# A change to a kernel

A Trainium2 kernel in raw Bass. Each change is traced through the code before it is run; then its result is given, and at the end why.

## The inputs

The reference program's inputs, by name, type and shape:

~~~text
x: float32 [2, 1024, 256]
ctx_1024: float32 [2, 64, 256]
L0_xattn_Wq: float32 [256, 256]
L0_xattn_bq: float32 [256]
L0_xattn_Wk: float32 [256, 256]
L0_xattn_bk: float32 [256]
L0_xattn_Wv: float32 [256, 256]
L0_xattn_bv: float32 [256]
L0_ffn_Wq: float32 [256, 512]
L0_ffn_Wkv: float32 [256, 1024]
L0_ffn_Ws: float32 [256, 8]
L0_ffn_Wo: float32 [8, 64, 256]
L0_ffn_bo: float32 [8, 256]
~~~

## The kernel

This version passes the check below. Parts that the changes do not touch are left out, as marked.

~~~python
from contextlib import ExitStack
import concourse.bass as bass
from concourse import mybir
P = 128
F32 = mybir.dt.float32
F32R = mybir.dt.float32r
ALU = mybir.AluOpType
ACT = mybir.ActivationFunctionType
AX = mybir.AxisListType
LN_EPS = 1e-5
TOP_K = 3
def build(nc, x, ctx_in, wq1, bq1, wk1, bk1, wv1, bv1, wq2, wkv2, ws2, wo2, bo2, out):
    B, T, C = x.shape
    KEYS = ctx_in.shape[1]
    H, DH, _ = wo2.shape
    HD = H * DH
    CC = C // P
    NT = T // P
    G = B * NT
    U = B * H
    SCALE = float(DH) ** -0.5
    HALF = 512
    NH = T // HALF
    ONES = DH
    VLO = DH + 2
# ... lines 26 to 39 stand in the diff
        def sem(name):
            sem_names[name] = top.enter_context(nc.semaphore(name))
            return sem_names[name]
        def sb(name, shape, dt=F32, stack=top):
            return stack.enter_context(nc.sbuf_tensor(name, shape, dt))
        ident = sb("ident", [P, P])
        ones_row = sb("ones_row", [1, P])
        zero = sb("zero", [P, 1])
        wqk_raw = sb("wqk_raw", [P, CC, P])
# ... lines 49 to 56 stand in the diff
        v_raw = sb("v_raw", [P, NT, DH])
        v_st = [sb(f"v_st{b}", [P, NT, VW], F32R) for b in range(B)]
        row_max = sb("row_max", [P, B, NT])
        neg_max = sb("neg_max", [NT, 2, P], F32R)
        den = sb("den", [WR, WL])
        rden = sb("rden", [WR, WL])
        gate = sb("gate", [WR, WL])
        weight = sb("weight", [WR, WL])
        def overlay(*stages):
            widest, got = 0, []
            for named in stages:
                size = sum(w * 4 for _, w in ((n, _width(s)) for n, s, _ in named))
                widest = max(widest, size)
                with ExitStack() as own:
                    got.append([sb(n, s, d, own) for n, s, d in named])
            sb(f"room{len(rooms)}", [P, widest // 4])
# ... lines 73 to 80 left out
        (wv_raw, wv_hi, wv_lo), stacks1 = overlay(
            [("wv_raw", [P, CC, HD], F32), ("wv_hi", [P, CC, HD], F32R), ("wv_lo", [P, CC, HD], F32R)],
            [(f"{n}1", [P, T], F32R) for n in ("kk", "qq", "k1", "qm")])
        kk, qq, k1, qm = zip(stacks0, stacks1)
        (xT_hi, xT_lo), (wo_raw, wo_hi, wo_lo, base0) = overlay(
            [("xT_hi", [P, CC, B * T], F32R), ("xT_lo", [P, CC, B * T], F32R)],
            [("wo_raw", [P, H, C], F32), ("wo_hi", [P, H, C], F32R), ("wo_lo", [P, H, C], F32R),
# ... lines 88 to 98 stand in the diff
             ("wvT", [P, CC, C], F32), ("kT1", [P, CC, P], F32), ("foldT", [P, CC, P], F32),
             ("fold_b", [1, P], F32), ("v1", [P, B, 2, C], F32),
             ("prob1", [P, B, NT * KEYS], F32), ("probT", [P, B, NT * KEYS], F32), ("bk_sb", [1, C], F32),
             ("bq_sb", [1, C], F32), ("bq_col", [P, CC], F32), ("bv_sb", [1, C], F32), ("bo_raw", [P, C], F32), ("bo_hi", [P, C], F32R),
             ("bo_lo", [P, C], F32R),
             ("shift", [P, G], F32),
# ... lines 105 to 111 stand in the diff
            [("base1", [P, NT, C], F32)])
        STAGES = 4
        v_stage = xnT[:, :, :].rearrange("p c n -> p (c n)").rearrange("p (s h t d) -> p s h t d", s=STAGES, h=H, t=2)
        psS = top.enter_context(nc.psum_tensor("psS", [P, 2, T], F32))
        psM = top.enter_context(nc.psum_tensor("psM", [P, T], F32))
        psO = top.enter_context(nc.psum_tensor("psO", [P, T], F32))
        def bank(n):
            return psS[:, n // 2, (n % 2) * HALF:(n % 2 + 1) * HALF]
        def pair_bank(g):
            r = g // 2 % 4
            whole = bank(2 + r) if r < 2 else psO[:, (r - 2) * HALF:(r - 1) * HALF]
            return whole[:, g % 2 * C:(g % 2 + 1) * C]
        def final_half(g):
            if g < NT:
                return psM[:, (g % 2) * HALF:(g % 2) * HALF + C]
            banks = (bank(0), bank(1), bank(2), bank(3), psO[:, 0:HALF], psO[:, HALF:2 * HALF], psM[:, 0:HALF], psM[:, HALF:2 * HALF])
            return banks[g - NT][:, 0:C]
# ... lines 129 to 140 left out
        xn_done = sem("xn_done")
        shift_done = sem("shift_done")
        xn2_done = sem("xn2_done")
# ... lines 144 to 161 left out
        out1_done = sem("out1_done")
        x1_done = sem("x1_done")
        wv_split = sem("wv_split")
        v_done = sem("v_done")
        v_kept = sem("v_kept")
        v_stored = [sem(f"v_stored{i}") for i in range(STAGES)]
        ws_split = sem("ws_split")
        logits_done = sem("logits_done")
        logits_kept = sem("logits_kept")
        v1_spread = sem("v1_spread")
# ... lines 172 to 178 stand in the diff
        gate_exp = sem("gate_exp")
        gate_step = sem("gate_step")
        gate_turned = sem("gate_turned")
        gate_kept = sem("gate_kept")
        gate_stored = sem("gate_stored")
        bias_done = sem("bias_done")
        base_done = sem("base_done")
# ... lines 186 to 188 left out
        qk_hi_kept = sem("qk_hi_kept")
        qk_lo_kept = sem("qk_lo_kept")
# ... lines 191 to 219 left out
        proj_done = sem("proj_done")
        final_done = sem("final_done")
        out_stored = sem("out_stored")
        x_tiles = x.rearrange("b (t p) c -> p (b t) c", p=P)
# ... lines 224 to 230 stand in the diff
        @block.sync
        def _(sp):
            for i in range(4):
                w = G // 4
# ... lines 235 to 241 left out
            sp.dma_start(ws_raw[:, :, :], ws2.rearrange("(cc p) h -> p cc h", p=P)).then_inc(small_landed, 16)
            sp.wait_ge(bo_cleared, 1)
            for row in (0, 32):
                sp.dma_start(bo_raw[row:row + H, :], bo2).then_inc(small_landed, 16)
# ... lines 246 to 251 left out
            def stack_pairs(v, b):
                if isinstance(v, int) and v < B:
                    sp.wait_ge(stacks_cleared[b], 1)
                    sp.wait_ge(qk_lo_kept, v + 1)
                else:
                    sp.wait_ge(stacks_free, v - 1)
                hi, lo = qk_hi[b], qk_lo[b]
                for dst, src in ((kk[b][0:DH, :], hi[DH:P, :]), (kk[b][DH:P, :], hi[DH:P, :]),
                                 (qq[b][0:DH, :], hi[0:DH, :]), (qq[b][DH:P, :], lo[0:DH, :])):
                    sp.dma_start(dst.bitcast(F32), src.bitcast(F32)).then_inc(pairs_set, 16)
            def stack_rest(b):
                for dst, src in ((k1[b][0:DH, :], qk_lo[b][DH:P, :]), (qm[b][0:DH, :], qk_hi[b][0:DH, :])):
                    sp.dma_start(dst.bitcast(F32), src.bitcast(F32)).then_inc(rest_set[b], 16)
# ... lines 265 to 268 left out
            def set_max(v, b):
                sp.wait_ge(max_split, 2 * (v + 1))
                for part in range(2):
                    sp.dma_start(qm[b][DH + part:DH + part + 1, :].bitcast(F32).rearrange("a (t p) -> a t p", p=P),
                                 neg_max[:, part, :].bitcast(F32)).then_inc(max_set, 16)
            def weigh(w, b):
# ... lines 275 to 277 left out
                sp.dma_start(gate[:, :], gate_rows[bass.ds(w * WR, WR), :]).then_inc(gate_fetched, 16)
                sp.wait_ge(num_kept, w + 1)
                sp.dma_start(den[:, :], num[DH:DH + 1, :].rearrange("a (t p) -> a t p", p=WL)).then_inc(den_moved, 16)
                sp.wait_ge(weight_done, w + 1)
                sp.dma_start(weight_d[b].rearrange("(t p) -> t p", p=WL), weight[:, :]).then_inc(weight_stored, 16)
                sp.wait_ge(weight_stored, 16 * (w + 1))
                sp.dma_start(wide[:, :], weight_d[b:b + 1, :].broadcast_to([DH, T])).then_inc(wide_fetched, 16)
            fetch_wqk(0)
            fetch_wqk(1)
# ... lines 287 to 296 stand in the diff
                sp.wait_ge(v_stored[i], 16 * (G // 2 // STAGES))
            fetch_v(0, 0, 0)
            sp.wait_ge(base_done, NT)
            sp.dma_start(base_d, x_sb[:, :, :]).then_inc(base_stored, 16)
# ... lines 301 to 320 left out
            for part in range(2):
                sp.dma_start(wo_raw[part * DH:(part + 1) * DH, :, :], wo2.rearrange("h d c -> d h c")).then_inc(wo_landed, 16)
# ... lines 323 to 327 left out
            for part, src in enumerate((o_hi, num)):
                sp.dma_start(o_st[part * DH:(part + 1) * DH, B - 1, H - 1, :].bitcast(F32), src[0:DH, :].bitcast(F32)).then_inc(last_o_set, 16)
# ... lines 330 to 334 left out
        def _(pool):
            nc.gpsimd.memset(ident[:, :], 0.0).then_inc(consts_set, 1)
            nc.gpsimd.memset(ones_row[:, :], 1.0).then_inc(consts_done, 1)
            nc.gpsimd.memset(before[:, :, :], 1.0).then_inc(consts_set, 1)
            nc.gpsimd.memset(zero[:, :], 0.0).then_inc(consts_set, 1)
            pool.wait_ge(consts_set, 3)
            nc.gpsimd.affine_select(out=ident[:, :], in_=ident[:, :], compare_op=ALU.not_equal, fill=1.0,
                                    base=0, pattern=[[-1, P]], channel_multiplier=1).then_inc(consts_done, 1)
            nc.gpsimd.affine_select(out=before[:, :, :], in_=before[:, :, :], compare_op=ALU.is_gt, fill=0.0,
# ... lines 344 to 347 left out
            def round_to(dst, src):
                return nc.gpsimd.tensor_tensor(dst, src, zero[:, :].unsqueeze(2).broadcast_to(src.shape), ALU.add)
            def split_wqk(h):
# ... lines 351 to 355 left out
                nc.gpsimd.tensor_tensor(wqk_lo[:, :, :], wqk_raw[:, :, :], wqk_hi[:, :, :], ALU.subtract).then_inc(wqk_split, 1)
            def split_v(v, b):
# ... lines 358 to 362 left out
                nc.gpsimd.tensor_tensor(v_st[b][:, :, VLO:VLO + DH], v_raw[:, :, :], v_st[b][:, :, 0:DH],
                                        ALU.subtract).then_inc(v_split, 1)
            def finish(w, h, b):
# ... lines 366 to 372 left out
                nc.gpsimd.tensor_tensor(num[0:DH, :], num[0:DH, :], o_hi[:, :], ALU.subtract).then_inc(out_split, 1)
# ... lines 374 to 376 left out
                for part, src in enumerate((o_hi, num)):
                    pool.dma_start(o_st[part * DH:(part + 1) * DH, b, bass.ds(h, 1), :].bitcast(F32).rearrange("p a t -> p (a t)"),
                                   src[0:DH, :].bitcast(F32)).then_inc(o_set, 16)
            def store_v(r):
                pool.wait_ge(v_kept, 2 * r + 2)
                b, t = divmod(2 * r, NT)
                pool.dma_start(v_d[b, :, :, t * DH:(t + 2) * DH].rearrange("h p n -> p h n"),
                               v_stage[:, r % STAGES].rearrange("p h t d -> p h (t d)")).then_inc(v_stored[r % STAGES], 16)
# ... lines 385 to 394 stand in the diff
            nc.gpsimd.tensor_tensor(wv_lo[:, :, :], wv_raw[:, :, :], wv_hi[:, :, :], ALU.subtract).then_inc(wv_split, 1)
            nc.gpsimd.tensor_copy(bo_hi[:, :], bo_raw[:, :]).then_inc(bo_split, 1)
            pool.wait_ge(bo_split, 1)
            nc.gpsimd.tensor_tensor(bo_lo[:, :], bo_raw[:, :], bo_hi[:, :], ALU.subtract).then_inc(bo_split, 1)
            nc.gpsimd.memset(gate_st[:, :].bitcast(F32), 0.0).then_inc(bo_split, 1)
# ... lines 400 to 423 left out
        def _(act):
            act.wait_ge(ctx_turned, 1)
            act.copy(ctxT[:, :, :], psO[:, 0:C]).then_inc(ctx_kept, 1)
            act.copy(wkT[:, :, :], psO[:, HALF:HALF + CC * C]).then_inc(ctx_kept, 1)
            act.copy(wvT[:, :, :], psM[:, 0:CC * C]).then_inc(ctx_kept, 1)
            def std(n):
                act.wait_ge(eps_added, n + 1)
                part = rstd[:, (n % B) * NT:(n % B + 1) * NT]
                act.activation(part, part, ACT.Sqrt).then_inc(std_done, 1)
            std(0)
            std(1)
            act.wait_ge(kv1_done, 1)
            act.copy(kT1[:, :, :], psO[:, 0:C]).then_inc(kv1_kept, 1)
            act.copy(bq_col[:, :], psM[:, HALF:HALF + CC]).then_inc(kv1_kept, 1)
            act.wait_ge(v1_cleared, 1)
            for b in range(B):
                for odd in range(2):
                    act.copy(v1[odd * KEYS:(odd + 1) * KEYS, b, odd, :],
# ... lines 442 to 448 stand in the diff
                act.wait_ge(xn_turned, k + 1)
                act.copy(xnT[:, :, 2 * k * P:(2 * k + 2) * P].rearrange("p c (g q) -> p g c q", q=P),
                         bank(k % 4).rearrange("p (g c q) -> p g c q", g=2, c=CC)).then_inc(xnT_kept, 1)
            def keep_xT_hi(k):
                act.wait_ge(xn_turned, G // 2 + k + 1)
                act.copy(xT_hi[:, :, 2 * k * P:(2 * k + 2) * P].rearrange("p c (g q) -> p g c q", q=P),
# ... lines 455 to 458 left out
            act.copy(foldT[:, :, :], psM[:, 0:C]).then_inc(fold_kept, 1)
            act.copy(fold_b[:, :], psM[0:1, HALF:HALF + P]).then_inc(fold_kept, 1)
            for k in range(2, G // 2):
                keep_xnT(k)
            for b in range(B):
                act.wait_ge(sub1_done, b + 1)
# ... lines 465 to 488 stand in the diff
                if g % 2 == 0 and r >= STAGES:
                    act.wait_ge(v_stored[r % STAGES], 16 * (r // STAGES))
# ... lines 491 to 497 stand in the diff
                    act.wait_ge(out_split, 3 * w)
                    act.wait_ge(den_moved, 16 * w)
                    act.wait_ge(o_set, 32 * w)
                act.copy(num[:, :], psO[0:DH + 1, :]).then_inc(num_kept, 1)
            def head(h, first=False, last=False):
                for b in range(B):
                    u = unit(h, b)
                    if not last:
                        keep_qk_hi(u + 2, b)
                    if not (first and b == 0):
                        keep_num(u - 1)
                    for t in range(NT):
# ... lines 510 to 512 left out
                        act.activation(prob[:, t % 2, :], psS[:, t % 2, :], ACT.Exp, scale=SCALE).then_inc(exp_done, 1)
# ... lines 514 to 516 left out
                        act.copy(prob_hi[:, t % NPH, :], prob[:, t % 2, :]).then_inc(hi_done, 1)
# ... lines 518 to 524 left out
            act.copy(wo_hi[:, :, :], wo_raw[:, :, :]).then_inc(wo_split, 1)
        @block.vector
        def _(dve):
            def norm_stats(n):
                for g in range(n % B * NT, (n % B + 1) * NT):
                    if n < B and g % 4 == 0:
                        dve.wait_ge(x_in[g // 4], 16)
                    if n >= B:
                        dve.wait_ge(x1_done, G * (n % B) // B + g % NT + 1)
                    dve.bn_stats(stats[:, g, :], x_sb[:, g, :]).then_inc(stats_done, 1)
                for g in range(n % B * NT, (n % B + 1) * NT):
                    dve.wait_ge(stats_done, NT * n + g % NT + 1)
                    dve.bn_aggr(mean_var[:, g, :], stats[:, g, :]).then_inc(var_done, 1)
                half = slice(n % B * NT, (n % B + 1) * NT)
                dve.wait_ge(var_done, NT * (n + 1))
                dve.tensor_scalar(rstd[:, half], mean_var[:, half, 1], LN_EPS, None, ALU.add).then_inc(eps_added, 1)
            def norm_half(n):
                half = slice(n % B * NT, (n % B + 1) * NT)
                dve.wait_ge(std_done, n + 1)
                dve.reciprocal(rstd[:, half], rstd[:, half]).then_inc(rstd_done, 1)
                dve.wait_ge(rstd_done, n + 1)
# ... lines 546 to 553 stand in the diff
            norm_stats(0)
            norm_stats(1)
            norm_half(0)
            norm_half(1)
            dve.memset(k1[0][DH:P, :].bitcast(F32), 1.0)
            dve.memset(qm[0][DH:P, :].bitcast(F32), 0.0).then_inc(stacks_cleared[0], 1)
            def weights1(b):
                half = slice(b * NT, (b + 1) * NT)
                dve.wait_ge(exp1_done, b + 1)
# ... lines 563 to 571 stand in the diff
            def keep_xT_lo(k):
                dve.wait_ge(xT_hi_kept, k + 1)
                view = slice(2 * k * P, (2 * k + 2) * P)
                dve.tensor_tensor(xT_lo[:, :, view].rearrange("p c (g q) -> p g c q", q=P),
                                  bank(k % 4).rearrange("p (g c q) -> p g c q", g=2, c=CC),
                                  xT_hi[:, :, view].rearrange("p c (g q) -> p g c q", q=P),
                                  ALU.subtract).then_inc(xT_lo_kept, 1)
            for b in range(B):
                half = slice(b * NT, (b + 1) * NT)
                dve.wait_ge(sc1_done, b + 1)
                scores1 = psM[:, b * HALF:(b + 1) * HALF].rearrange("p (t k) -> p t k", k=KEYS)
                dve.reduce_max(mx1[:, half], scores1, AX.X).then_inc(max1_done, 1)
# ... lines 584 to 605 stand in the diff
            def split_max(v):
                dve.wait_ge(max_turned, v + 1)
                if not (isinstance(v, int) and v == 0):
                    dve.wait_ge(max_set, 32 * v)
                dve.tensor_scalar(neg_max[:, 0, :], psS[0:NT, 0, 0:P], -1.0, None, ALU.mult).then_inc(max_split, 1)
# ... lines 611 to 616 stand in the diff
            dve.reciprocal(g_sig[:, :, :], g_exp[:, :, :]).then_inc(gate_step, 1)
            dve.wait_ge(gate_step, 2)
            ahead = xn[:, 0:4, :].rearrange("p g c -> p (g c)").rearrange("p (g h k) -> p g h k", h=H, k=H)
            tied = xn[:, 4:8, :].rearrange("p g c -> p (g c)").rearrange("p (g h k) -> p g h k", h=H, k=H)
            other = g_sig[:, :, :].unsqueeze(2).broadcast_to([P, G, H, H])
            own = g_sig[:, :, :].unsqueeze(3).broadcast_to([P, G, H, H])
            dve.wait_ge(xn_turned, G)
            dve.tensor_tensor(ahead, other, own, ALU.is_gt).then_inc(gate_step, 1)
            dve.tensor_tensor(tied, other, own, ALU.is_equal).then_inc(gate_step, 1)
            dve.wait_ge(gate_step, 4)
            dve.wait_ge(consts_done, 4)
            dve.tensor_tensor(tied, tied, before[:, :, :].unsqueeze(1).broadcast_to([P, G, H, H]), ALU.mult).then_inc(gate_step, 1)
            dve.wait_ge(gate_step, 5)
            dve.tensor_tensor(ahead, ahead, tied, ALU.add).then_inc(gate_step, 1)
            dve.wait_ge(gate_step, 6)
            dve.reduce_sum(g_rank[:, :, :], ahead, AX.X).then_inc(gate_step, 1)
            dve.wait_ge(gate_step, 7)
            dve.tensor_scalar(g_rank[:, :, :], g_rank[:, :, :], float(TOP_K), None, ALU.is_lt).then_inc(gate_step, 1)
            dve.wait_ge(gate_step, 8)
# ... lines 636 to 655 stand in the diff
                    dve.wait_ge(pv_done, n - 1)
                dve.tensor_tensor(prob_lo[:, t % 2, :], prob[:, t % 2, :], prob_hi[:, t % NPH, :], ALU.subtract).then_inc(lo_done, 1)
            def weigh(w):
                dve.wait_ge(den_moved, 16 * (w + 1))
# ... lines 660 to 665 left out
            def head(h, first=False, last=False):
                for b in range(B):
                    u = unit(h, b)
                    more = not (last and b == B - 1)
                    if not (first and b == 0):
                        split_max(u)
                        low_part(NT * u - 1, NT - 1)
                    if not last:
                        keep_qk_lo(u + 2, b)
                    for t in range(NT):
                        if more:
                            find_max(u + 1, (b + 1) % B, t)
# ... lines 678 to 688 left out
            dve.tensor_tensor(wo_lo[:, :, :], wo_raw[:, :, :], wo_hi[:, :, :], ALU.subtract).then_inc(wo_split, 1)
            weigh(U - 1)
            def finish_tile(g):
                dve.wait_ge(proj_done, g + 1)
                base = (base0, base1)[g // NT]
                src = final_half(g)
                dve.tensor_tensor(base[:, g % NT, :], src, base[:, g % NT, :], ALU.add).then_inc(final_done, 1)
# ... lines 696 to 702 left out
            dve.tensor_tensor(num[0:DH, :], num[0:DH, :], o_hi[:, :], ALU.subtract).then_inc(out_split, 1)
# ... lines 704 to 706 left out
        def _(pe):
            pe.wait_ge(consts_done, 4)
            pe.wait_ge(ctx_landed, 16 * 7)
            for cc in range(CC):
                pe.transpose(psO[:, cc * P:(cc + 1) * P], ctx_sb[:, cc * P:(cc + 1) * P], ident[:, :])
            for ps, w_sb in ((psO[:, HALF:2 * HALF], wk_sb), (psM[:, 0:HALF], wv_sb)):
                for cc in range(CC):
                    for dd in range(CC):
                        mm = pe.transpose(ps[:, cc * C + dd * P:cc * C + (dd + 1) * P],
# ... lines 716 to 722 stand in the diff
                    pe.wait_ge(xT_lo_kept, k - 3)
                dst = bank(k % 4)
                for j in range(2):
                    for cc in range(CC):
                        mm = pe.transpose(dst[:, (j * CC + cc) * P:(j * CC + cc + 1) * P],
                                          xn[:, 2 * k + j, cc * P:(cc + 1) * P], ident[:, :])
                mm.then_inc(xn_turned, 1)
            pe.wait_ge(ctx_kept, 3)
            for dd in range(CC):
                for cc in range(CC):
                    pe.matmul(psO[:, dd * P:(dd + 1) * P], wkT[:, cc, dd * P:(dd + 1) * P], ctxT[:, cc, :],
                              start=(cc == 0), stop=False)
                pe.matmul(psO[:, dd * P:(dd + 1) * P], bk_sb[:, dd * P:(dd + 1) * P], ones_row[:, :],
                          start=False, stop=True)
                pe.matmul(psM[:, HALF + dd:HALF + dd + 1], bq_sb[:, dd * P:(dd + 1) * P], ones_row[:, 0:1],
                          start=True, stop=True)
            for cc in range(CC):
                pe.matmul(psO[:, HALF:HALF + C], ctxT[:, cc, :], wvT[:, cc, :], start=(cc == 0), stop=False)
            pe.matmul(psO[:, HALF:HALF + C], ones_row[:, :], bv_sb[:, :], start=False, stop=True).then_inc(kv1_done, 1)
            for k in range(2):
                turn_xn(0, k)
            pe.wait_ge(kv1_kept, 2)
            for cc in range(CC):
                for dd in range(CC):
                    pe.matmul(psM[:, cc * P:(cc + 1) * P], wq_sb[:, dd, cc * P:(cc + 1) * P], kT1[:, dd, :],
                              start=(dd == 0), stop=(dd == CC - 1))
            for dd in range(CC):
                mm = pe.matmul(psM[0:1, HALF:HALF + P], bq_col[:, dd:dd + 1], kT1[:, dd, :],
                               start=(dd == 0), stop=(dd == CC - 1))
            mm.then_inc(fold_done, 1)
            for k in range(2, G // 2):
                turn_xn(0, k)
            def turn_prob(b):
                pe.wait_ge(exp1_done, b + 1)
                for pair in range(NT // 2):
                    mm = pe.transpose(bank(b)[:, pair * P:(pair + 1) * P], prob1[:, b, pair * P:(pair + 1) * P], ident[:, :])
                mm.then_inc(prob1_turned, 1)
            pe.wait_ge(fold_kept, 2)
            for b in range(B):
                pe.wait_ge(xnT_kept, G // 4 * (b + 1))
                keys = slice(b * KEYS, (b + 1) * KEYS)
                pe.matmul(psM[:, b * HALF:(b + 1) * HALF], ones_row[:, :],
                          fold_b[:, keys].unsqueeze(1).broadcast_to([1, NT, KEYS]), start=True, stop=False)
                for t in range(NT):
# ... lines 767 to 769 left out
                    for cc in range(CC):
                        mm = pe.matmul(psM[:, b * HALF + t * KEYS:b * HALF + (t + 1) * KEYS],
                                       xnT[:, cc, g * P:(g + 1) * P], foldT[:, cc, keys],
                                       start=False, stop=(t == NT - 1 and cc == CC - 1))
                mm.then_inc(sc1_done, 1)
            pe.wait_ge(v1_spread, 2 * B)
            def out1(b):
                for g in range(b * NT, (b + 1) * NT, 2):
                    if g >= 8:
                        pe.wait_ge(x1_done, g - 6)
                    t = g % NT
                    for odd in range(2):
                        mm = pe.matmul(pair_bank(g + odd), probT[:, b, t // 2 * P:(t // 2 + 1) * P], v1[:, b, odd, :],
                                       start=True, stop=True)
                    mm.then_inc(out1_done, 1)
            pe.wait_ge(probT_kept, 1)
            out1(0)
# ... lines 787 to 799 stand in the diff
            def max_tile(v, b, t):
                for half in range(NH):
                    mm = pe.matmul(psM[:, half * HALF:(half + 1) * HALF], qq[b][:, t * P:(t + 1) * P],
                                   kk[b][:, half * HALF:(half + 1) * HALF], start=True, stop=True)
                mm.then_inc(max_scores, 1)
            def turn_max(v, b):
                pe.wait_ge(max_found, NT * (v + 1))
                if not (isinstance(v, int) and v == 0):
                    pe.wait_ge(exp_done, NT * v - 1)
# ... lines 809 to 829 stand in the diff
                    pe.wait_ge(v_kept, g - 3)
                terms = ((xT_hi, wv_hi), (xT_hi, wv_lo), (xT_lo, wv_hi))
                for n, (xT, w) in enumerate(terms):
                    for cc in range(CC):
                        mm = pe.matmul(bank(g % 4), xT[:, cc, g * P:(g + 1) * P], w[:, cc, :],
                                       start=(n == 0 and cc == 0), stop=(n == 2 and cc == CC - 1))
# ... lines 836 to 869 stand in the diff
                for half in range(NH):
                    pe.matmul(psS[:, t % 2, half * HALF:(half + 1) * HALF], kk[b][:, t * P:(t + 1) * P],
                              qq[b][:, half * HALF:(half + 1) * HALF], start=True, stop=False)
                if t == 0:
                    pe.wait_ge(max_set, 32 * (u + 1))
                for half in range(NH):
                    mm = pe.matmul(psS[:, t % 2, half * HALF:(half + 1) * HALF], k1[b][:, t * P:(t + 1) * P],
                                   qm[b][:, half * HALF:(half + 1) * HALF], start=False, stop=True)
                mm.then_inc(scores_done, 1)
            def pv_tile(w, b, t, between=None):
                if t == 0:
                    pe.wait_ge(v_split, 2 * (w + 1))
                    if isinstance(w, int) and w == 0:
                        pe.wait_ge(base_done, NT)
# ... lines 884 to 888 left out
                for half in range(NH):
                    mm = pe.matmul(psO[0:DH + 2, half * HALF:(half + 1) * HALF], with_ones,
                                   hi[:, half * HALF:(half + 1) * HALF], start=(t == 0), stop=False)
                    if t == NT - 1 - LAG and half == 0:
                        mm.then_inc(stacks_free, 1)
                for half in range(NH):
                    pe.matmul(psO[0:DH, half * HALF:(half + 1) * HALF], v_lo,
                              hi[:, half * HALF:(half + 1) * HALF], start=False, stop=False)
                if between:
                    between()
                for half in range(NH):
                    mm = pe.matmul(psO[0:DH + 2, half * HALF:(half + 1) * HALF], with_ones,
                                   lo[:, half * HALF:(half + 1) * HALF], start=False, stop=(t == NT - 1))
                mm.then_inc(pv_done, 1)
            def head(h, first=False, last=False):
                for b in range(B):
                    u = unit(h, b)
                    more = not (last and b == B - 1)
                    def next_max(m):
                        if not more:
                            return
                        if m == 0:
                            pe.wait_ge(pairs_set, 64 * (u + 2))
                            if last:
                                pe.wait_ge(qk_lo_kept, U)
                            else:
                                pe.wait_ge(qk_lo_kept, u + 3)
# ... lines 916 to 922 left out
                    if not last:
                        if b == 0:
                            pe.wait_ge(wqk_split, 2 * (h + 2))
                        project(u + 2, b)
# ... lines 927 to 942 left out
            def project_out(g, heads):
                b, t = divmod(g, NT)
                for h in heads:
                    for w in (wo_hi, wo_lo):
                        mm = pe.matmul(final_half(g), o_st[:, b, h, t * P:(t + 1) * P], w[:, h, :],
                                       start=(h == 0 and w is wo_hi), stop=(h == H - 1 and w is wo_lo))
                return mm
# ... lines 950 to 964 left out
def kernel(**inputs):
# ... lines 966 to 971 left out
    for name in _INS:
        a = _np.ascontiguousarray(inputs[name])
        arrays[f"in_{name}_dram"] = a
        args.append(nc.dram_tensor(f"in_{name}_dram", a.shape, _mybir.dt.from_np(a.dtype), kind="ExternalInput").ap())
    shape = inputs['x'].shape
    args.append(nc.dram_tensor("out_0_dram", shape, _mybir.dt.from_np(_np.dtype("float32")), kind="ExternalOutput").ap())
# ... lines 978 to 980 left out
~~~

## The check

Each version is built for the chip and then run in the instruction-level simulator with its race detector on. The run must end, and the outputs must be finite and agree with the reference within bounds. A version can fail by a data race, a semaphore race, a deadlock, NaN or inf, wrong values, a read of memory that it has not written, or a refusal by the build. The simulator fills memory that was never written with NaN and refuses most reads of bytes that still belong to an earlier tile. The race detector takes semaphore waits and drains, with what follows from them, as order. Queue order serves between TensorE's matmuls and transposes, except in the row-tile case below; on another engine it does not order a compute instruction's write after an earlier compute instruction's read, whatever the distance. It also counts as data races, when nothing orders them, two engines on one PSUM bank and 32-partition quadrant, reads included; two matmuls from different row tiles of one tiling mode into one bank and quadrant; and two Pool instructions in which different Q7 cores both read or both write the same 16 partitions, the cores being counted from each operand's start partition. A wait on an engine's compute instruction covers its earlier compute instructions. Most reads of SBUF or PSUM bytes last written under another tensor's name are refused, padding included.

## Change 1, to the kernel above

~~~diff
--- before.py
+++ after.py
@@ -26,14 +26,16 @@
     VW = 2 * DH + 2
     NPH = 4
     LAG = 2
-    FIRST_MAX, GATES_AT, GATES_BACK_AT = 6, 8, 5
+    FIRST_MAX, GATES_AT = 6, 7
+    ACT_NORMS = 12
+    BIAS_AT = 10
     WEIGH_AT = 0
     WL = 16
     WR = T // WL
     assert B == 2 and C == CC * P and B * KEYS == P and 2 * DH == P and U * NT == P and NT == 8
     base_d = nc.dram_tensor("base_d", (P, G, C), F32, kind="Internal").ap()
     v_d = nc.dram_tensor("v_d", (B, H, P, NT * DH), F32, kind="Internal").ap()
-    gate_d = nc.dram_tensor("gate_d", (P, P), F32, kind="Internal").ap()
+    gate_d = nc.dram_tensor("gate_d", (3, P, P), F32, kind="Internal").ap()
     weight_d = nc.dram_tensor("weight_d", (B, T), F32, kind="Internal").ap()
     with ExitStack() as top:
         sem_names = {}
@@ -49,8 +51,7 @@
         wqk_hi = sb("wqk_hi", [P, CC, P], F32R)
         wqk_lo = sb("wqk_lo", [P, CC, P], F32R)
         ws_raw = sb("ws_raw", [P, CC, H])
-        ws_hi = sb("ws_hi", [P, CC, H], F32R)
-        ws_lo = sb("ws_lo", [P, CC, H], F32R)
+        ws_parts = sb("ws_parts", [P, CC, 2, H], F32R)
         qk_hi = [sb(f"qk_hi{b}", [P, T], F32R) for b in range(B)]
         qk_lo = [sb(f"qk_lo{b}", [P, T], F32R) for b in range(B)]
         stacks0 = [sb(f"{n}0", [P, T], F32R) for n in ("kk", "qq", "k1", "qm")]
@@ -88,11 +89,11 @@
              ("base0", [P, NT, C], F32)])
         (x_sb, xn, xnT, logits, gate_st), (o_st,) = overlay(
             [("x_sb", [P, G, C], F32), ("xn", [P, G, C], F32), ("xnT", [P, CC, B * T], F32),
-             ("logits", [H, B * T], F32), ("gate_st", [P, B * T], F32R)],
+             ("logits", [2 * H, B * T], F32), ("gate_st", [P, B * T], F32R)],
             [("o_st", [P, B, H, T], F32R)])
         (ctx_sb, ctxT, wk_sb, wv_sb, wq_sb, wkT, wvT, kT1, foldT, fold_b, v1, prob1, probT,
          bk_sb, bq_sb, bq_col, bv_sb, bo_raw, bo_hi, bo_lo, shift,
-         stats, mean_var, rstd, mx1, sum1, rsum1, g_exp, g_sig, g_rank, g_unit, g_unitT, before), \
+         stats, mean_var, rstd, mx1, sum1, rsum1, g_exp, g_sig, g_rank, g_unit, g_hi, g_lo, g_unitT, before), \
             (prob, prob_hi, prob_lo, num, wide, o_hi), (base1,) = overlay(
             [("ctx_sb", [P, C], F32), ("ctxT", [P, CC, P], F32), ("wk_sb", [P, CC, C], F32),
              ("wv_sb", [P, CC, C], F32), ("wq_sb", [P, CC, C], F32), ("wkT", [P, CC, C], F32),
@@ -105,7 +106,8 @@
              ("stats", [P, G, 6], F32), ("mean_var", [P, G, 2], F32), ("rstd", [P, G], F32),
              ("mx1", [P, G], F32), ("sum1", [P, G], F32), ("rsum1", [P, G], F32),
              ("g_exp", [P, G, H], F32), ("g_sig", [P, G, H], F32), ("g_rank", [P, G, H], F32),
-             ("g_unit", [P, P], F32), ("g_unitT", [P, P], F32), ("before", [P, H, H], F32)],
+             ("g_unit", [P, P], F32), ("g_hi", [P, P], F32R), ("g_lo", [P, P], F32R),
+             ("g_unitT", [P, 3, P], F32), ("before", [P, H, H], F32)],
             [("prob", [P, 2, T], F32), ("prob_hi", [P, NPH, T], F32R),
              ("prob_lo", [P, 2, T], F32R), ("num", [DH + 1, T], F32), ("wide", [DH, T], F32),
              ("o_hi", [DH, T], F32R)],
@@ -172,7 +174,7 @@
         bo_cleared = sem("bo_cleared")
         v1_cleared = sem("v1_cleared")
         gate_row = sem("gate_row")
-        gate_split = sem("gate_split")
+        logits_summed = sem("logits_summed")
         gates_back = sem("gates_back")
         bo_split = sem("bo_split")
         logits_turned = sem("logits_turned")
@@ -224,7 +226,7 @@
         out_tiles = out.rearrange("b (t p) c -> p (b t) c", p=P)
         wq_heads = wq2.rearrange("(cc p) n -> p cc n", p=P)
         wkv_heads = wkv2.rearrange("(cc p) n -> p cc n", p=P)
-        gate_rows = gate_d.rearrange("r (a i) -> (r a) i", i=WL)
+        gate_rows = gate_d[0].rearrange("r (a i) -> (r a) i", i=WL)
         def unit(h, b):
             return B * h + b
         block = top.enter_context(nc.Block())
@@ -287,10 +289,12 @@
             stack_pairs(0, 0)
             stack_rest(0)
             sp.wait_ge(gate_row, 1)
-            sp.dma_start(gate_d, g_unitT[:, :]).then_inc(gate_stored, 16)
+            sp.dma_start(gate_d.rearrange("k r i -> r k i"), g_unitT[:, :, :]).then_inc(gate_stored, 16)
             sp.wait_ge(gate_stored, 16)
-            sp.dma_start(logits[:, :].rearrange("h (g i) -> h g i", i=P),
-                         gate_d.rearrange("(h g) i -> h g i", h=H)).then_inc(gates_back, 16)
+            sp.wait_ge(bo_split, 3)
+            for part, row in enumerate((0, 32)):
+                sp.dma_start(gate_st[row:row + H, :].bitcast(F32),
+                             gate_d[1 + part].rearrange("(h g) i -> h (g i)", h=H)).then_inc(gates_back, 16)
             set_max(0, 0)
             stack_pairs(1, 1)
             for i in range(STAGES):
@@ -385,10 +389,10 @@
             nc.gpsimd.memset(bo_raw[:, :], 0.0).then_inc(bo_cleared, 1)
             split_wqk(0)
             pool.wait_ge(small_landed, 48)
-            nc.gpsimd.tensor_tensor(ws_hi[:, :, :], ws_raw[:, :, :], zero[:, :].unsqueeze(2).broadcast_to([P, CC, H]),
+            nc.gpsimd.tensor_tensor(ws_parts[:, :, 0, :], ws_raw[:, :, :], zero[:, :].unsqueeze(2).broadcast_to([P, CC, H]),
                                     ALU.add).then_inc(ws_split, 1)
             pool.wait_ge(ws_split, 1)
-            nc.gpsimd.tensor_tensor(ws_lo[:, :, :], ws_raw[:, :, :], ws_hi[:, :, :], ALU.subtract).then_inc(ws_split, 1)
+            nc.gpsimd.tensor_tensor(ws_parts[:, :, 1, :], ws_raw[:, :, :], ws_parts[:, :, 0, :], ALU.subtract).then_inc(ws_split, 1)
             pool.wait_ge(wv_landed, 16)
             round_to(wv_hi[:, :, :], wv_raw[:, :, :]).then_inc(wv_split, 1)
             pool.wait_ge(wv_split, 1)
@@ -442,7 +446,7 @@
                              psO[b * KEYS:(b + 1) * KEYS, HALF:HALF + C]).then_inc(v1_spread, 1)
             def norm_half(n):
                 act.wait_ge(shift_done, n - B + 1)
-                for g in range(n % B * NT, (n % B + 1) * NT):
+                for g in range(n % B * NT, NT if n == B else ACT_NORMS):
                     act.activation(xn[:, g, :], x_sb[:, g, :], ACT.Identity, bias=shift[:, g:g + 1],
                                    scale=rstd[:, g:g + 1]).then_inc(xn2_done, 1)
             def keep_xnT(k):
@@ -465,24 +469,24 @@
                 act.activation(prob1[:, b, :], prob1[:, b, :], ACT.Exp).then_inc(exp1_done, 1)
                 act.wait_ge(prob1_turned, b + 1)
                 act.copy(probT[:, b, :], bank(b)).then_inc(probT_kept, 1)
-            def keep_qk_hi(z, b):
+            def keep_qk_hi(z, b, src=psM):
                 act.wait_ge(qk_done, z + 1)
-                act.copy(qk_hi[b][:, :], psM[:, :]).then_inc(qk_hi_kept, 1)
+                act.copy(qk_hi[b][:, :], src[:, :]).then_inc(qk_hi_kept, 1)
             std(2)
             norm_half(2)
+            std(3)
             for k in range(G // 4):
                 keep_xT_hi(k)
-            std(3)
             norm_half(3)
-            keep_qk_hi(0, 0)
             for k in range(G // 4, G // 2):
                 keep_xT_hi(k)
-            keep_qk_hi(1, 1)
+            keep_qk_hi(0, 0, psM)
+            keep_qk_hi(1, 1, psO)
             for c in range(4):
                 act.wait_ge(logits_done, c + 1)
-                act.copy(logits[:, c * HALF:(c + 1) * HALF], psO[0:H, (c % 2) * HALF:(c % 2 + 1) * HALF]).then_inc(logits_kept, 1)
-            act.wait_ge(logits_turned, 1)
-            act.activation(g_exp[:, :, :], psO[:, 0:G * H], ACT.Exp, scale=-1.0).then_inc(gate_exp, 1)
+                act.copy(logits[:, c * HALF:(c + 1) * HALF], psM[0:2 * H, (c % 2) * HALF:(c % 2 + 1) * HALF]).then_inc(logits_kept, 1)
+            act.wait_ge(logits_summed, 1)
+            act.activation(g_exp[:, :, :], g_rank[:, :, :], ACT.Exp, scale=-1.0).then_inc(gate_exp, 1)
             for g in range(G):
                 act.wait_ge(v_done, g + 1)
                 r = g // 2
@@ -491,7 +495,7 @@
                 act.copy(v_stage[:, r % STAGES, :, g % 2, :], bank(g % 4).rearrange("p (h d) -> p h d", d=DH)).then_inc(v_kept, 1)
                 if g == GATES_AT:
                     act.wait_ge(gate_turned, 1)
-                    act.copy(g_unitT[:, :], psO[:, HALF:HALF + P]).then_inc(gate_row, 1)
+                    act.copy(g_unitT[:, :, :], psO[:, HALF:HALF + 3 * P]).then_inc(gate_row, 1)
             def keep_num(w):
                 act.wait_ge(pv_done, NT * (w + 1))
                 if not (isinstance(w, int) and w == 0):
@@ -546,8 +550,9 @@
                 if n >= B:
                     dve.scalar_tensor_tensor(out=shift[:, half], in0=mean_var[:, half, 0], scalar=-1.0, in1=rstd[:, half],
                                              op0=ALU.mult, op1=ALU.mult).then_inc(shift_done, 1)
+                if n == B:
                     return
-                for g in range(n % B * NT, (n % B + 1) * NT):
+                for g in range(n * NT if n < B else ACT_NORMS, (n % B + 1) * NT):
                     dve.tensor_scalar(xn[:, g, :], x_sb[:, g, :], mean_var[:, g, 0:1], rstd[:, g:g + 1],
                                       ALU.subtract, ALU.mult).then_inc(xn_done, 1)
             dve.memset(v1[:, :, :, :], 0.0).then_inc(v1_cleared, 1)
@@ -563,9 +568,9 @@
                 dve.reduce_sum(sum1[:, half], prob1[:, b, :].rearrange("p (t k) -> p t k", k=KEYS), AX.X).then_inc(sum1_done, 1)
                 dve.wait_ge(sum1_done, b + 1)
                 dve.reciprocal(rsum1[:, half], sum1[:, half]).then_inc(rsum1_done, 1)
-            def add_cross(b):
+            def add_cross(b, tiles=range(NT)):
                 dve.wait_ge(rsum1_done, b + 1)
-                for g in range(b * NT, (b + 1) * NT):
+                for g in (b * NT + t for t in tiles):
                     dve.wait_ge(out1_done, g // 2 + 1)
                     dve.scalar_tensor_tensor(out=x_sb[:, g, :], in0=pair_bank(g), scalar=rsum1[:, g:g + 1],
                                              in1=x_sb[:, g, :], op0=ALU.mult, op1=ALU.add).then_inc(x1_done, 1)
@@ -584,22 +589,23 @@
                 dve.wait_ge(max1_done, b + 1)
                 dve.tensor_tensor(prob1[:, b, :].rearrange("p (t k) -> p t k", k=KEYS), scores1,
                                   mx1[:, half].unsqueeze(2).broadcast_to([P, NT, KEYS]), ALU.subtract).then_inc(sub1_done, 1)
-                weights1(b)
+                if b == 0:
+                    weights1(0)
             add_cross(0)
+            weights1(1)
             norm_stats(2)
-            add_cross(1)
+            add_cross(1, range(2))
             norm_half(2)
+            add_cross(1, range(2, NT))
             norm_stats(3)
             norm_half(3)
-            for k in range(G // 4):
+            for k in range(G // 2):
                 keep_xT_lo(k)
-            def keep_qk_lo(z, b):
+            def keep_qk_lo(z, b, src=psM):
                 dve.wait_ge(qk_hi_kept, z + 1)
-                dve.tensor_tensor(qk_lo[b][:, :], psM[:, :], qk_hi[b][:, :], ALU.subtract).then_inc(qk_lo_kept, 1)
-            keep_qk_lo(0, 0)
-            for k in range(G // 4, G // 2):
-                keep_xT_lo(k)
-            keep_qk_lo(1, 1)
+                dve.tensor_tensor(qk_lo[b][:, :], src[:, :], qk_hi[b][:, :], ALU.subtract).then_inc(qk_lo_kept, 1)
+            keep_qk_lo(0, 0, psM)
+            keep_qk_lo(1, 1, psO)
             def find_max(v, b, t):
                 dve.wait_ge(max_scores, NT * v + t + 1)
                 dve.reduce_max(row_max[:, b, t:t + 1], psM[:, :], AX.X).then_inc(max_found, 1)
@@ -611,6 +617,8 @@
                 dve.wait_ge(max_split, 2 * v + 1)
                 dve.scalar_tensor_tensor(out=neg_max[:, 1, :], in0=psS[0:NT, 0, 0:P], scalar=-1.0, in1=neg_max[:, 0, :],
                                          op0=ALU.mult, op1=ALU.subtract).then_inc(max_split, 1)
+            dve.wait_ge(logits_turned, 1)
+            dve.reduce_sum(g_rank[:, :, :], psO[:, 0:2 * G * H].rearrange("p (g a h) -> p g h a", a=2, h=H), AX.X).then_inc(logits_summed, 1)
             dve.wait_ge(gate_exp, 1)
             dve.tensor_scalar(g_exp[:, :, :], g_exp[:, :, :], 1.0, None, ALU.add).then_inc(gate_step, 1)
             dve.wait_ge(gate_step, 1)
@@ -636,20 +644,24 @@
             dve.tensor_tensor(g_unit[:, :].rearrange("p (h b t) -> p b t h", b=B, t=NT),
                               g_rank[:, :, :].rearrange("p (b t) h -> p b t h", b=B),
                               g_sig[:, :, :].rearrange("p (b t) h -> p b t h", b=B), ALU.mult).then_inc(gate_step, 1)
-            for t in range(NT):
-                find_max(0, 0, t)
-                if t == GATES_BACK_AT:
-                    dve.wait_ge(gates_back, 16)
-                    dve.wait_ge(bo_split, 3)
-                    dve.tensor_copy(gate_st[0:H, :], logits[:, :]).then_inc(gate_split, 1)
-                    dve.wait_ge(gate_split, 1)
-                    dve.tensor_tensor(gate_st[32:32 + H, :], logits[:, :], gate_st[0:H, :], ALU.subtract).then_inc(gate_split, 1)
-            split_max(0)
-            for r in range(G // 2):
+            dve.wait_ge(gate_step, 9)
+            dve.tensor_copy(g_hi[:, :], g_unit[:, :]).then_inc(gate_step, 1)
+            dve.wait_ge(gate_step, 10)
+            dve.tensor_tensor(g_lo[:, :], g_unit[:, :], g_hi[:, :], ALU.subtract).then_inc(gate_step, 1)
+            def add_bias(r):
                 dve.wait_ge(bias_done, r + 1)
                 two = x_sb[:, 2 * r:2 * r + 2, :]
                 dve.tensor_tensor(two, psO[:, (r % 2) * HALF:(r % 2 + 1) * HALF].rearrange("p (g c) -> p g c", c=C),
                                   two, ALU.add).then_inc(base_done, 1)
+            for g in range(FIRST_MAX, G):
+                if g < FIRST_MAX + NT:
+                    find_max(0, 0, g - FIRST_MAX)
+                if g == FIRST_MAX + NT:
+                    split_max(0)
+                if g >= BIAS_AT:
+                    add_bias(g - BIAS_AT)
+            for r in range(G - BIAS_AT, G // 2):
+                add_bias(r)
             def low_part(n, t):
                 dve.wait_ge(hi_done, n + 1)
                 if not (isinstance(n, int) and n < 2):
@@ -716,7 +728,12 @@
                                           w_sb[:, dd, cc * P:(cc + 1) * P], ident[:, :])
             mm.then_inc(ctx_turned, 1)
             def turn_xn(n, k):
-                pe.wait_ge((xn_done, xn2_done)[n], 2 * k + 2)
+                if n == 0:
+                    pe.wait_ge(xn_done, 2 * k + 2)
+                elif 2 * k < ACT_NORMS:
+                    pe.wait_ge(xn2_done, 2 * k + 2)
+                else:
+                    pe.wait_ge(xn_done, G + 2 * k + 2 - ACT_NORMS)
                 if n == 0 and k >= 4:
                     pe.wait_ge(xnT_kept, k - 3)
                 if n == 1 and k >= 4:
@@ -787,13 +804,13 @@
             turn_prob(1)
             pe.wait_ge(probT_kept, 2)
             out1(1)
-            for k in range(G // 4):
+            for k in range(G // 2):
                 turn_xn(1, k)
-            def project(z, b):
+            def project(z, b, dst=psM):
                 for n, (w, xT) in enumerate(((wqk_hi, xT_hi), (wqk_hi, xT_lo), (wqk_lo, xT_hi))):
                     for cc in range(CC):
                         for half in range(NH):
-                            mm = pe.matmul(psM[:, half * HALF:(half + 1) * HALF], w[:, cc, :],
+                            mm = pe.matmul(dst[:, half * HALF:(half + 1) * HALF], w[:, cc, :],
                                            xT[:, cc, b * T + half * HALF:b * T + (half + 1) * HALF],
                                            start=(n == 0 and cc == 0), stop=(n == 2 and cc == CC - 1))
                 mm.then_inc(qk_done, 1)
@@ -809,21 +826,31 @@
                 pe.transpose(psS[0:NT, 0, 0:P], row_max[:, b, :], ident[:, :]).then_inc(max_turned, 1)
             pe.wait_ge(xT_lo_kept, G // 4)
             pe.wait_ge(wqk_split, 2)
-            project(0, 0)
-            for k in range(G // 4, G // 2):
-                turn_xn(1, k)
+            project(0, 0, psM)
             pe.wait_ge(xT_lo_kept, G // 2)
+            project(1, 1, psO)
+            pe.wait_ge(ws_split, 2)
             pe.wait_ge(qk_lo_kept, 1)
-            project(1, 1)
-            pe.wait_ge(ws_split, 2)
             for c in range(4):
                 if c >= 2:
                     pe.wait_ge(logits_kept, c - 1)
-                for n, (w, xT) in enumerate(((ws_hi, xT_hi), (ws_hi, xT_lo), (ws_lo, xT_hi))):
+                for xT in (xT_hi, xT_lo):
                     for cc in range(CC):
-                        mm = pe.matmul(psO[0:H, (c % 2) * HALF:(c % 2 + 1) * HALF], w[:, cc, :], xT[:, cc, c * HALF:(c + 1) * HALF],
-                                       start=(n == 0 and cc == 0), stop=(n == 2 and cc == CC - 1))
+                        mm = pe.matmul(psM[0:2 * H, (c % 2) * HALF:(c % 2 + 1) * HALF], ws_parts[:, cc, :, :].rearrange("p a h -> p (a h)"),
+                                       xT[:, cc, c * HALF:(c + 1) * HALF],
+                                       start=(xT is xT_hi and cc == 0), stop=(xT is xT_lo and cc == CC - 1))
                 mm.then_inc(logits_done, 1)
+            def gate_bias(r):
+                if r == 0:
+                    pe.wait_ge(gates_back, 32)
+                    pe.wait_ge(bo_split, 2)
+                if r >= 2:
+                    pe.wait_ge(base_done, r - 1)
+                for g in (2 * r, 2 * r + 1):
+                    dst = psO[:, (r % 2) * HALF + g % 2 * C:(r % 2) * HALF + (g % 2 + 1) * C]
+                    for w in (bo_hi, bo_lo):
+                        mm = pe.matmul(dst, gate_st[:, g * P:(g + 1) * P], w[:, :], start=(w is bo_hi), stop=(w is bo_lo))
+                mm.then_inc(bias_done, 1)
             pe.wait_ge(wv_split, 2)
             for g in range(G):
                 if g >= 4:
@@ -836,34 +863,31 @@
                 mm.then_inc(v_done, 1)
                 if g == 0:
                     pe.wait_ge(logits_kept, 4)
+                    pe.wait_ge(qk_lo_kept, 2)
                     for j in range(G):
-                        mm = pe.transpose(psO[:, j * H:(j + 1) * H], logits[:, j * P:(j + 1) * P], ident[0:H, 0:H])
+                        mm = pe.transpose(psO[:, 2 * j * H:2 * (j + 1) * H], logits[:, j * P:(j + 1) * P],
+                                          ident[0:2 * H, 0:2 * H])
                     mm.then_inc(logits_turned, 1)
                 t = g - FIRST_MAX
                 if t == 0:
-                    pe.wait_ge(qk_lo_kept, 2)
                     pe.wait_ge(pairs_set, 64)
                 if 0 <= t < NT:
                     if t:
                         pe.wait_ge(max_found, t)
                     max_tile(0, 0, t)
-                if g == G - 1:
-                    pe.wait_ge(v_kept, G - 3)
+                if t == NT:
+                    pe.wait_ge(v_kept, 13)
                     turn_max(0, 0)
                 if g == GATES_AT:
-                    pe.wait_ge(gate_step, 9)
-                    pe.transpose(psO[:, HALF:HALF + P], g_unit[:, :], ident[:, :]).then_inc(gate_turned, 1)
+                    pe.wait_ge(gate_step, 11)
+                    for part, src in enumerate((g_unit[:, :], g_hi[:, :].bitcast(F32), g_lo[:, :].bitcast(F32))):
+                        mm = pe.transpose(psO[:, HALF + part * P:HALF + (part + 1) * P], src, ident[:, :])
+                    mm.then_inc(gate_turned, 1)
+                if g >= BIAS_AT:
+                    gate_bias(g - BIAS_AT)
+            for r in range(G - BIAS_AT, G // 2):
+                gate_bias(r)
             pe.wait_ge(v_kept, G)
-            pe.wait_ge(gate_split, 2)
-            pe.wait_ge(gate_row, 1)
-            for r in range(G // 2):
-                if r >= 2:
-                    pe.wait_ge(base_done, r - 1)
-                for g in (2 * r, 2 * r + 1):
-                    dst = psO[:, (r % 2) * HALF + g % 2 * C:(r % 2) * HALF + (g % 2 + 1) * C]
-                    for w in (bo_hi, bo_lo):
-                        mm = pe.matmul(dst, gate_st[:, g * P:(g + 1) * P], w[:, :], start=(w is bo_hi), stop=(w is bo_lo))
-                mm.then_inc(bias_done, 1)
             def score_tile(u, b, t, first):
                 if not (first and t < 2):
                     pe.wait_ge(exp_done, NT * u + t - 1)
~~~

### Trace

1. Hunks in order.
 - Constants: `FIRST_MAX, GATES_AT = 6, 7`, `ACT_NORMS = 12`, `BIAS_AT = 10`; `gate_d` becomes (3, P, P).
 - `ws_parts` replaces `ws_hi`/`ws_lo`; `logits` gets 2H rows; `g_hi`, `g_lo` are added and `g_unitT` gets three planes.
 - Semaphore `gate_split` goes, `logits_summed` comes.
 - SP: stores three planes of gates and loads `gate_st` rows 0 and 32 straight from DRAM; `gates_back` now reaches 32.
 - Pool: writes the two halves of `ws_parts`.
 - ACT: `norm_half` does tiles 0..7 then 8..11; `std(3)` moves ahead of the copies; `keep_qk_hi` takes psM or psO; logits come from psM; the exp reads `g_rank`.
 - DVE: norms tiles 12..15; `weights1(1)` and `add_cross(1)` are moved, the latter split; `reduce_sum` of the logits is added; `find_max` and `add_bias` are interleaved.
 - PE: `turn_xn` waits change, all eight round-1 turns run together, `project(1, 1, psO)`, 2H-wide logits, three gate transposes, `gate_bias` inside the v loop.

2. Sizes are B=2, H=8, G=16, NT=8, U=16. `ws_parts[:, cc, :, :]` merges to 16 columns, so the logits occupy `psM[0:16, ...]`, matching `logits` [16, 2048]. Each transposed tile fills 16 columns of psO, 256 in all, and `reduce_sum` over `"p (g a h) -> p g h a"` adds the two parts. The third term, w_lo times xT_lo, is an extra small one. The shapes agree.

3. Does the logits stage overwrite live PSUM? psM was last read by `keep_qk_lo(0, 0, psM)`, and `pe.wait_ge(qk_lo_kept, 1)` precedes the first logits matmul. The psO transposes at g=0 follow `qk_lo_kept, 2`, which covers the psO reads of unit 1. `max_tile` at g=6 follows `logits_kept, 4` from g=0. Closed by those three waits.

4. Is the gate round trip ordered and free of a cycle? DVE reaches `gate_step` 11 before any `find_max`. PE at g=7 waits `max_found, 1`, issues `max_tile` 1, and then waits `gate_step, 11`; DVE needs only `max_scores` 1 for the former. ACT copies 384 columns after `gate_turned`. SP waits `gate_row`, stores, waits 16, waits `bo_split, 3` for the memset of `gate_st`, and loads. PE at g=10 waits `gates_back, 32`, both loads complete. SP's `set_max` stands after those loads, so it does not hold them. The order is complete.

5. Does `gate_bias` in the loop collide with psO readers? r=0 writes psO columns 0..511, whose reader `reduce_sum` precedes `gate_step`. r=1 writes the second half, read by ACT before `gate_row`, hence before `gates_back`. For r>=2 there is `base_done, r - 1`. At g=13 PE issues `max_tile` 7 and bias 3; at g=14 it waits `max_found, 8`, turns the maxima, then issues bias 4. DVE does find 7, bias 3, `split_max(0)`, bias 4. The sequences match. `turn_max` writes bank 0 after `v_kept, 13`, which is the copy of g=12, that bank's last reader.

6. Norm counts: ACT posts 8 + 4 = 12 on `xn2_done`; DVE posts 16 + 4 on `xn_done`. For k=6 the wait is 16+12+2-12 = 18, for k=7 it is 20. Tiles 12..15 of `xn` were read by PE in round 0, and DVE's `sc1_done` wait follows those transposes. These agree.

7. The moved `add_cross(1)` remains. Which banks does it read, and what holds back PE's next write there? `pair_bank` gives r = g//2 % 4: tiles 8, 9 lie in bank(2); tiles 10, 11 have 5 % 4 = 1, so bank(3); tiles 12..15 lie in psO. Before, the whole of `add_cross(1)` preceded `norm_half(2)` on DVE, so its `shift_done` covered every read. Now the order is:
 - `add_cross(1, range(2))`: tiles 8, 9
 - `norm_half(2)`: posts `shift_done` 1
 - `add_cross(1, range(2, NT))`: tiles 10..15

8. On the PE side, after `out1(1)`, `for k in range(G // 2): turn_xn(1, k)` writes `bank(k % 4)`.
 - k=0 and k=1 write banks 0 and 1, last read by ACT for `probT`; `probT_kept, 2` covers them.
 - k=2 writes bank(2) after `xn2_done, 6`. ACT posted that after `shift_done` 1, and a wait on a DVE instruction covers its earlier ones, so tiles 8 and 9 are read. Ordered.
 - k=3 writes bank(3) after `xn2_done, 8`. All eight activations depend only on `act.wait_ge(shift_done, n - B + 1)`, value 1. The reads of tiles 10 and 11 come after that increment on DVE.

9. Could another wait order them? `out1(1)` waits `x1_done, g - 6`: 2, 4, 6, 8 for g = 8, 10, 12, 14. Tiles 10 and 11 are counts 11 and 12. The `xT_lo_kept` wait begins at k=4, after the k=3 write. ACT's `std(3)`, which waits for later DVE work, stands after `norm_half(2)`, so `xn2_done` 8 does not imply it. `turn_xn` prints no other wait. Nothing orders `scalar_tensor_tensor(... in0=pair_bank(g) ...)` for g = 10, 11 before PE's transposes into bank(3). It is a write-after-read across engines on the same bytes; the Trainium skill's PSUM page also names two engines on one bank and quadrant as a collision that the hardware does not arbitrate.

10. The psO reads of tiles 12..15 are safe: `project(1, 1, psO)` follows `xT_lo_kept, 8`, later on DVE. `project(0, 0, psM)` follows `xT_lo_kept, 4`, past all score reads. No cycle appears in std(3): DVE's remaining cross tiles need only `out1_done`, which PE posts before any round-1 turn.

11. Weighing: the missing order on bank(3) is in the instruction stream on every schedule, though timing may often hide it in the values. No deadlock, illegal operand or unwritten read was found ahead of it. The forecast is a data race between PE's `turn_xn(1, 3)` and DVE's `add_cross(1, range(2, NT))`.

Verdict before the run: it fails with a data race (chance of passing: 6 in 100).

### Result

The version failed with a data race.

~~~text
PsumBankConflict: PSUM bank conflict (core 0): PE WRITE(psS) and the earlier DVE READ(psS) both use PSUM bank 3, partitions 0-31, and nothing orders them: the earlier instruction is DVE instruction #94 and engine PE is only synchronized with DVE instructions through #92.
Prior Instruction I-1421 : DVE TensorScalarPtr wait:S[out1_done]>=6 out=[dt.float32@x_sb_set+2816:[[4096, 128], [1, 256]]] in=[dt.float32@psS_set+1792:[[2048, 128], [1, 256]], dt.float32@rsum1_set+11:[[16, 128], [1, 1]], dt.float32@x_sb_set+2816:[[4096, 128], [1, 256]]] op0=AluOpType.mult reverse0=False op1=AluOpType.add reverse1=False apply_transpose=False is_tensor_scalar_addr=False is_scalar_tensor_tensor=True is_tensor_tensor_scan=False negate_second_output=False  update:S[x1_done]++1
Current Instruction I-2249 :  PE Matmult wait:S[xn2_done]>=8 out=[dt.float32@psS_set+1536:[[2048, 128], [1, 128]]] in=[dt.float32@ident_set:[[128, 128], [1, 128]], dt.float32@xn_set+1536:[[4096, 128], [1, 128]]] start_tensor_calc=True stop_tensor_calc=True is_transpose=True tile_size=(128, 128) tile_position=(0, 0) 
~~~

## Trying a fix

Step 9 found this. The PE write at `psS_set+1536` under `xn2_done` >= 8 is `turn_xn(1, 3)`; DVE #94, reading `psS_set+1792` with `rsum1_set+11`, is tile 11. PE knows DVE only through #92. A repair must make that turn wait for `x1_done` 12, which keeps the split `add_cross(1)`.

~~~diff
--- before.py
+++ after.py
@@ -735,4 +735,6 @@
                 else:
                     pe.wait_ge(xn_done, G + 2 * k + 2 - ACT_NORMS)
+                if n == 1 and k == 3:
+                    pe.wait_ge(x1_done, 12)
                 if n == 0 and k >= 4:
                     pe.wait_ge(xnT_kept, k - 3)
~~~

`x1_done` rises once per tile in DVE order, so 12 covers tiles 10 and 11, the readers of bank 3; the later increments follow the counted ones. Those DVE instructions need only `out1_done`, posted before this wait, and `std_done` 3 from ACT, so no cycle arises. Later turns of that bank wait on `xT_lo_kept`. The remaining risk is a second fault in the reworked gate path or in left-out lines, which the first message hid. Chance of passing: 86 in 100.

The patched version passed the check.

The run confirms that `x1_done` 12 orders bank 3; the patched version was not run on a chip. The patch cures the fault, and only the turn k = 3 gives up starting before the read of tile 11. "A repair must make that turn wait" is too strong: splitting `add_cross(1)` at `range(4)` would also put both reads before `shift_done`. "need only `out1_done`" leaves out DVE's own `rsum1_done` and `rstd_done`, which it meets itself.

## Why change 1 failed

Two engines on one PSUM bank and quadrant need an order, whichever columns they touch. The rule comes from the message and the PSUM page. In the passing kernel the whole of `add_cross(1)` preceded `norm_half(2)` on DVE, so the wait on ACT's norms covered every read. That page says that the hardware does not arbitrate, so on a chip a run can end with an error and wrong data if the two overlap in time (not run).

The trace in hindsight. The deciding steps were 8 and 9, and they hold. The named pair touches different columns (1536 to 1663 against 1792 to 2047); the four transposes of k = 3 cover the bank.

Step 2, "The third term, w_lo times xT_lo": the added product is the fourth, since the old code already had three.

Step 10, "need only `out1_done`": `add_cross` also has `dve.wait_ge(rsum1_done, b + 1)`, met by DVE's earlier `weights1(1)`; no cycle results.

The patched version passed, which settles for the simulator the doubts closed in steps 3 to 6.

To carry over. When a consumer's reads are moved after the increment that used to cover them, recheck every later writer of the bytes they read, and in PSUM of the bank and quadrant: a wait on a compute instruction's increment covers that instruction and that engine's earlier compute instructions, not its later ones.
